# Idle matrix products on TensorE ahead of the transposes, the attention units and the layer-0 expert loop, with the waits that time them

A Trainium2 kernel in raw Bass, reviewed for correctness before it was run.

## The reference

~~~python
import numpy as np
import jax
import jax.numpy as jnp
def _softmax(x, axis=-1):
    return jax.nn.softmax(x, axis=axis)
def _gelu(x):
    return jax.nn.gelu(x, approximate=True)
def _silu(x):
    return jax.nn.silu(x)
def _sigmoid(x):
    return jax.nn.sigmoid(x)
def _layernorm(x, axis=-1, eps=1e-05):
    m = jnp.mean(x, axis=axis, keepdims=True)
    v = jnp.var(x, axis=axis, keepdims=True)
    return (x - m) / jnp.sqrt(v + eps)
def _scatter_add(tgt, idx, src, axis=0):
    return tgt.at[idx].add(src)
def _segment_sum(src, seg, n):
    return jax.ops.segment_sum(src, seg, n)
kernel_name = 'mk_sandwich_d2_jaxref_r8_42716a'
def setup_inputs(seed: int=0):
    np.random.seed(seed)
    _w = jnp.asarray
    def _L0_attn_setup():
        import jax, jax.numpy as jnp
        import numpy as np
        D_MODEL = 256
        N_HEADS = 16
        HEAD_DIM = D_MODEL // N_HEADS
        B, T = (2, 256)
        key = jax.random.key(seed)
        ks = jax.random.split(key, 9)
        s = 0.02
        x = jax.random.normal(ks[0], (B, T, D_MODEL), dtype=jnp.float32)
        Wq = jax.random.normal(ks[1], (N_HEADS, D_MODEL, HEAD_DIM), dtype=jnp.float32) * s
        bq = jax.random.normal(ks[2], (N_HEADS, HEAD_DIM), dtype=jnp.float32) * s
        Wk = jax.random.normal(ks[3], (N_HEADS, D_MODEL, HEAD_DIM), dtype=jnp.float32) * s
        bk = jax.random.normal(ks[4], (N_HEADS, HEAD_DIM), dtype=jnp.float32) * s
        Wv = jax.random.normal(ks[5], (N_HEADS, D_MODEL, HEAD_DIM), dtype=jnp.float32) * s
        bv = jax.random.normal(ks[6], (N_HEADS, HEAD_DIM), dtype=jnp.float32) * s
        Wo = jax.random.normal(ks[7], (D_MODEL, D_MODEL), dtype=jnp.float32) * s
        bo = jax.random.normal(ks[8], (D_MODEL,), dtype=jnp.float32) * s
        return {'x': x, 'Wq': Wq, 'bq': bq, 'Wk': Wk, 'bk': bk, 'Wv': Wv, 'bv': bv, 'Wo': Wo, 'bo': bo}
    _L0_attn_in = _L0_attn_setup()
    def _L0_ffn_setup():
        import jax, jax.numpy as jnp
        import numpy as np
        B, S, H = (1, 64, 256)
        I = 192
        E = 32
        K = 4
        SCALE = 1.8
        key = jax.random.key(seed)
        ks = jax.random.split(key, 9)
        init = lambda k, shape: jax.random.normal(k, shape, jnp.float32) * (1.0 / np.sqrt(shape[-1]))
        return {'x': jax.random.normal(ks[0], (B, S, H), jnp.float32), 'router_w': init(ks[1], (E, H)), 'router_b': jnp.zeros((E,), jnp.float32), 'gate_w': init(ks[2], (E, I, H)), 'up_w': init(ks[3], (E, I, H)), 'down_w': init(ks[4], (E, H, I)), 'shared_gate_w': init(ks[5], (I, H)), 'shared_up_w': init(ks[6], (I, H)), 'shared_down_w': init(ks[7], (H, I))}
    _L0_ffn_in = _L0_ffn_setup()
    def _L1_attn_setup():
        import jax, jax.numpy as jnp
        import numpy as np
        D_MODEL = 256
        NUM_HEADS = 16
        D_K = D_MODEL // NUM_HEADS
        SEQ = 256
        BATCH = 2
        THETA = 10000.0
        def _rope_tables(seq_len, d_k, theta, dtype):
            pos = jnp.arange(seq_len, dtype=dtype)[:, None]
            inv = theta ** (-(jnp.arange(0, d_k, 2, dtype=dtype) / d_k))
            ang = pos * inv
            sin = jnp.repeat(jnp.sin(ang), 2, axis=1)
            cos = jnp.repeat(jnp.cos(ang), 2, axis=1)
            return (sin, cos)
        def _apply_rope(x, sin, cos):
            xp = x.reshape(x.shape[:-1] + (x.shape[-1] // 2, 2))
            swapped = jnp.stack((-xp[..., 1], xp[..., 0]), axis=-1).reshape(x.shape)
            return x * cos + swapped * sin
        key = jax.random.key(seed)
        ks = jax.random.split(key, 5)
        s = 1.0 / np.sqrt(D_MODEL)
        return {'x': jax.random.normal(ks[0], (BATCH, SEQ, D_MODEL), jnp.float32), 'wq': jax.random.normal(ks[1], (D_MODEL, D_MODEL), jnp.float32) * s, 'wk': jax.random.normal(ks[2], (D_MODEL, D_MODEL), jnp.float32) * s, 'wv': jax.random.normal(ks[3], (D_MODEL, D_MODEL), jnp.float32) * s, 'wo': jax.random.normal(ks[4], (D_MODEL, D_MODEL), jnp.float32) * s}
    _L1_attn_in = _L1_attn_setup()
    def _L1_ffn_setup():
        import jax, jax.numpy as jnp
        import numpy as np
        B, S, H = (2, 256, 256)
        E, K, F = (32, 4, 176)
        FS = 704
        EPS = 1e-06
        CAP = 128
        key = jax.random.key(seed)
        ks = jax.random.split(key, 10)
        s = 0.02
        return {'hidden_states': jax.random.normal(ks[0], (B, S, H), jnp.float32), 'w_norm': 1.0 + 0.02 * jax.random.normal(ks[1], (H,), jnp.float32), 'w_router': s * jax.random.normal(ks[2], (H, E), jnp.float32), 'w_gate': s * jax.random.normal(ks[3], (E, H, F), jnp.float32), 'w_up': s * jax.random.normal(ks[4], (E, H, F), jnp.float32), 'w_down': s * jax.random.normal(ks[5], (E, F, H), jnp.float32), 'sw_gate': s * jax.random.normal(ks[6], (H, FS), jnp.float32), 'sw_up': s * jax.random.normal(ks[7], (H, FS), jnp.float32), 'sw_down': s * jax.random.normal(ks[8], (FS, H), jnp.float32), 'w_shared_gate': s * jax.random.normal(ks[9], (H, 1), jnp.float32)}
    _L1_ffn_in = _L1_ffn_setup()
    _d = {'L0_attn_x': _L0_attn_in['x'], 'L0_attn_Wq': _L0_attn_in['Wq'], 'L0_attn_bq': _L0_attn_in['bq'], 'L0_attn_Wk': _L0_attn_in['Wk'], 'L0_attn_bk': _L0_attn_in['bk'], 'L0_attn_Wv': _L0_attn_in['Wv'], 'L0_attn_bv': _L0_attn_in['bv'], 'L0_attn_Wo': _L0_attn_in['Wo'], 'L0_attn_bo': _L0_attn_in['bo'], 'L0_ffn_router_w': _L0_ffn_in['router_w'], 'L0_ffn_router_b': _L0_ffn_in['router_b'], 'L0_ffn_gate_w': _L0_ffn_in['gate_w'], 'L0_ffn_up_w': _L0_ffn_in['up_w'], 'L0_ffn_down_w': _L0_ffn_in['down_w'], 'L0_ffn_shared_gate_w': _L0_ffn_in['shared_gate_w'], 'L0_ffn_shared_up_w': _L0_ffn_in['shared_up_w'], 'L0_ffn_shared_down_w': _L0_ffn_in['shared_down_w'], 'L1_attn_wq': _L1_attn_in['wq'], 'L1_attn_wk': _L1_attn_in['wk'], 'L1_attn_wv': _L1_attn_in['wv'], 'L1_attn_wo': _L1_attn_in['wo'], 'L1_ffn_w_norm': _L1_ffn_in['w_norm'], 'L1_ffn_w_router': _L1_ffn_in['w_router'], 'L1_ffn_w_gate': _L1_ffn_in['w_gate'], 'L1_ffn_w_up': _L1_ffn_in['w_up'], 'L1_ffn_w_down': _L1_ffn_in['w_down'], 'L1_ffn_sw_gate': _L1_ffn_in['sw_gate'], 'L1_ffn_sw_up': _L1_ffn_in['sw_up'], 'L1_ffn_sw_down': _L1_ffn_in['sw_down'], 'L1_ffn_w_shared_gate': _L1_ffn_in['w_shared_gate']}
    _x0 = _d['L0_attn_x']
    _d['L0_attn_x'] = jax.random.normal(jax.random.fold_in(jax.random.key(seed), 1), (1, 1024, 256), dtype=_x0.dtype)
    del _x0
    return _d
def reference(L0_attn_x, L0_attn_Wq, L0_attn_bq, L0_attn_Wk, L0_attn_bk, L0_attn_Wv, L0_attn_bv, L0_attn_Wo, L0_attn_bo, L0_ffn_router_w, L0_ffn_router_b, L0_ffn_gate_w, L0_ffn_up_w, L0_ffn_down_w, L0_ffn_shared_gate_w, L0_ffn_shared_up_w, L0_ffn_shared_down_w, L1_attn_wq, L1_attn_wk, L1_attn_wv, L1_attn_wo, L1_ffn_w_norm, L1_ffn_w_router, L1_ffn_w_gate, L1_ffn_w_up, L1_ffn_w_down, L1_ffn_sw_gate, L1_ffn_sw_up, L1_ffn_sw_down, L1_ffn_w_shared_gate):
    def _L0_attn_ref(x, Wq, bq, Wk, bk, Wv, bv, Wo, bo):
        import jax, jax.numpy as jnp
        import numpy as np
        D_MODEL = 256
        N_HEADS = 16
        HEAD_DIM = D_MODEL // N_HEADS
        B, T = (2, 256)
        Bn, Tn, C = x.shape
        H, _, D = Wq.shape
        scale = D ** (-0.5)
        q = jnp.einsum('btc,hcd->bhtd', x, Wq) + bq[None, :, None, :]
        k = jnp.einsum('btc,hcd->bhtd', x, Wk) + bk[None, :, None, :]
        v = jnp.einsum('btc,hcd->bhtd', x, Wv) + bv[None, :, None, :]
        scores = jnp.einsum('bhtd,bhsd->bhts', q, k) * scale
        neg = jnp.finfo(scores.dtype).min
        causal = jnp.triu(jnp.full((Tn, Tn), neg, dtype=scores.dtype), k=1)
        probs = jax.nn.softmax(scores + causal, axis=-1)
        y = jnp.einsum('bhts,bhsd->bhtd', probs, v)
        y = y.transpose(0, 2, 1, 3).reshape(Bn, Tn, H * D)
        return y @ Wo + bo
    def _L0_ffn_ref(x, router_w, router_b, gate_w, up_w, down_w, shared_gate_w, shared_up_w, shared_down_w):
        import jax, jax.numpy as jnp
        import numpy as np
        B, S, H = (1, 64, 256)
        I = 192
        E = 32
        K = 4
        SCALE = 1.8
        b, s, h = x.shape
        xf = x.reshape(-1, h).astype(jnp.float32)
        logits = xf @ router_w.T + router_b
        top_vals, top_idx = jax.lax.top_k(logits, K)
        rw = jax.nn.softmax(top_vals, axis=-1) * SCALE
        combine = jnp.einsum('tke,tk->te', jax.nn.one_hot(top_idx, E, dtype=xf.dtype), rw)
        g = jax.nn.silu(jnp.einsum('th,eih->tei', xf, gate_w))
        u = jnp.einsum('th,eih->tei', xf, up_w)
        routed = jnp.einsum('tei,ehi,te->th', g * u, down_w, combine)
        sg = jax.nn.silu(xf @ shared_gate_w.T)
        su = xf @ shared_up_w.T
        shared = sg * su @ shared_down_w.T
        return (routed + shared).reshape(b, s, h)
    def _L1_attn_ref(x, wq, wk, wv, wo):
        import jax, jax.numpy as jnp
        import numpy as np
        D_MODEL = 256
        NUM_HEADS = 16
        D_K = D_MODEL // NUM_HEADS
        SEQ = 256
        BATCH = 2
        THETA = 10000.0
        def _rope_tables(seq_len, d_k, theta, dtype):
            pos = jnp.arange(seq_len, dtype=dtype)[:, None]
            inv = theta ** (-(jnp.arange(0, d_k, 2, dtype=dtype) / d_k))
            ang = pos * inv
            sin = jnp.repeat(jnp.sin(ang), 2, axis=1)
            cos = jnp.repeat(jnp.cos(ang), 2, axis=1)
            return (sin, cos)
        def _apply_rope(x, sin, cos):
            xp = x.reshape(x.shape[:-1] + (x.shape[-1] // 2, 2))
            swapped = jnp.stack((-xp[..., 1], xp[..., 0]), axis=-1).reshape(x.shape)
            return x * cos + swapped * sin
        B, S, D = x.shape
        H, dk = (NUM_HEADS, D_K)
        q = jnp.einsum('bsd,hkd->bhsk', x, wq.reshape(H, dk, D))
        k = jnp.einsum('bsd,hkd->bhsk', x, wk.reshape(H, dk, D))
        v = jnp.einsum('bsd,hkd->bhsk', x, wv.reshape(H, dk, D))
        sin, cos = _rope_tables(S, dk, THETA, x.dtype)
        q = _apply_rope(q, sin, cos)
        k = _apply_rope(k, sin, cos)
        scores = jnp.einsum('bhqk,bhsk->bhqs', q, k) / jnp.sqrt(jnp.asarray(dk, x.dtype))
        causal = jnp.triu(jnp.ones((S, S), dtype=bool), k=1)
        scores = jnp.where(causal, -jnp.inf, scores)
        attn = jax.nn.softmax(scores, axis=-1)
        out = jnp.einsum('bhqs,bhsv->bqhv', attn, v).reshape(B, S, H * dk)
        return jnp.einsum('bsf,df->bsd', out, wo)
    def _L1_ffn_ref(hidden_states, w_norm, w_router, w_gate, w_up, w_down, sw_gate, sw_up, sw_down, w_shared_gate):
        import jax, jax.numpy as jnp
        import numpy as np
        B, S, H = (2, 256, 256)
        E, K, F = (32, 4, 176)
        FS = 704
        EPS = 1e-06
        CAP = 128
        inp = hidden_states
        xf = inp.astype(jnp.float32)
        var = jnp.mean(xf * xf, axis=-1, keepdims=True)
        x = (w_norm * (xf * jax.lax.rsqrt(var + EPS))).astype(inp.dtype)
        Bq, Sq, Hq = x.shape
        x = x.reshape(-1, Hq)
        T = Bq * Sq
        logits = x @ w_router
        probs = jax.nn.softmax(logits.astype(jnp.float32), axis=-1)
        w_topk, sel = jax.lax.top_k(probs, K)
        w_topk = w_topk.astype(x.dtype)
        flat_e = sel.reshape(-1)
        order = jnp.argsort(flat_e)
        sorted_e = flat_e[order]
        counts = jnp.zeros((E,), jnp.int32).at[flat_e].add(1)
        starts = jnp.cumsum(counts) - counts
        pos = jnp.arange(T * K) - starts[sorted_e]
        tok = order // K
        valid = pos < CAP
        dest = jnp.where(valid, pos, CAP)
        buf = jnp.zeros((E, CAP + 1, Hq), x.dtype).at[sorted_e, dest].set(x[tok])
        buf = buf[:, :CAP]
        g = jnp.einsum('ech,ehf->ecf', buf, w_gate)
        u = jnp.einsum('ech,ehf->ecf', buf, w_up)
        y = jnp.einsum('ecf,efh->ech', jax.nn.silu(g) * u, w_down)
        wv = w_topk.reshape(-1)[order] * valid.astype(x.dtype)
        gath = y[sorted_e, jnp.minimum(pos, CAP - 1)]
        out = jnp.zeros((T, Hq), x.dtype).at[tok].add(gath * wv[:, None])
        sh = jax.nn.silu(x @ sw_gate) * (x @ sw_up) @ sw_down
        sh = jax.nn.sigmoid(x @ w_shared_gate) * sh
        out = out + sh
        return inp + out.reshape(Bq, Sq, Hq)
    x = L0_attn_x
    x = x + _layernorm(_L0_attn_ref(_layernorm(x, axis=-1), L0_attn_Wq, L0_attn_bq, L0_attn_Wk, L0_attn_bk, L0_attn_Wv, L0_attn_bv, L0_attn_Wo, L0_attn_bo), axis=-1)
    x = x + _layernorm(_L0_ffn_ref(_layernorm(x, axis=-1), L0_ffn_router_w, L0_ffn_router_b, L0_ffn_gate_w, L0_ffn_up_w, L0_ffn_down_w, L0_ffn_shared_gate_w, L0_ffn_shared_up_w, L0_ffn_shared_down_w), axis=-1)
    x = x + _layernorm(_L1_attn_ref(_layernorm(x, axis=-1), L1_attn_wq, L1_attn_wk, L1_attn_wv, L1_attn_wo), axis=-1)
    x = x + _layernorm(_L1_ffn_ref(_layernorm(x, axis=-1), L1_ffn_w_norm, L1_ffn_w_router, L1_ffn_w_gate, L1_ffn_w_up, L1_ffn_w_down, L1_ffn_sw_gate, L1_ffn_sw_up, L1_ffn_sw_down, L1_ffn_w_shared_gate), axis=-1)
    return x
_drawn_inputs = setup_inputs
def setup_inputs(seed=0):
    import zlib
    import numpy as np
    out = dict(_drawn_inputs(seed))
    spreads = {'L0_ffn_router_b': (0.0, 0.1)}
    factors = {'L0_attn_bq': 5.406,
     'L0_attn_bk': 8.0,
     'L1_ffn_w_norm': 8.0,
     'L1_ffn_w_router': 8.0,
     'L1_ffn_w_gate': 8.0,
     'L1_ffn_w_up': 8.0,
     'L1_ffn_w_down': 8.0,
     'L1_ffn_sw_gate': 8.0,
     'L1_ffn_sw_up': 8.0,
     'L1_ffn_sw_down': 8.0,
     'L1_ffn_w_shared_gate': 8.0}
    for name, (base, spread) in spreads.items():
        noise = np.random.default_rng([zlib.crc32(name.encode()), seed]).standard_normal(out[name].shape)
        drawn = base * np.exp(spread * noise) if base else spread * noise
        out[name] = jnp.asarray(drawn.astype(out[name].dtype))
    for name, factor in factors.items():
        out[name] = (out[name] * factor).astype(out[name].dtype)
    return out
~~~

## The kernel before

This version passed the check below.

Parts that the change does not touch are left out, as marked.

~~~python
import numpy as np
import concourse.bass as bass
from concourse import mybir
from contextlib import ExitStack
F32 = mybir.dt.float32
BF16 = mybir.dt.bfloat16
I32 = mybir.dt.int32
U32 = mybir.dt.uint32
ALU = mybir.AluOpType
ACT = mybir.ActivationFunctionType
AX = mybir.AxisListType
P = 128
T = 1024
NT = T // P
D = 256
KD = D // P
H = 16
DH = D // H
HG = 4
NG = H // HG
CH = 512
NC = T // CH
TPC = CH // P
E = 32
K = 4
SCALE = DH ** -0.5
LN_EPS = 1e-5
RMS_EPS = 1e-6
BIG = 1.0e30
SKIP = float(1 << 20)
CAP = 128
PARTS = 3
Q_PARTS = (0, 0, 0, 1, 1, 1, 2)
K_PARTS = (0, 1, 2, 0, 1, 2, 0)
HM = H // KD
NPROD = 7
KQ = NPROD * DH
NSH = 2
KX = KQ + NSH
GP = HG * DH
INTER = (192, 176)
SHARED = (192, 704)
HALF = P // 2
FULL = 1
SFULL = tuple(w // P for w in SHARED)
UPC = 2 * FULL + 1
EW = KD * UPC * P + D
TILES = (64, 32)
E0 = (0, TILES[0])
R0 = (0, TILES[0] // 4)
NR = (E, E + 1)
SLOT_TILES = ((0, 2), (2, NT))
RING = 4
SLOTS_AT = D
GATES_AT = D + K
TOKEN_AT = D + 2 * K
W = TOKEN_AT + 1
# ... lines 58 to 62 left out
STEPS = exp_steps()
NSTEP = len(STEPS)
# ... lines 65 to 73 left out
MAX_UNITS = max_units()
NMAX = len(MAX_UNITS)
CHUNK_UNITS = [sum(u[1] < TPC * (c + 1) for u in MAX_UNITS) for c in range(NC)]
RB = 3
PB = 3
OWN_RATE, NEXT_RATE = 4, (5, 4, 4, 4)
OWN_AHEAD, NEXT_AHEAD = 10, 10
ROWS_AT = (6, NSTEP - 2)
# ... lines 82 to 117 left out
SCHEDULE = schedule()
UNITS = [x for x in SCHEDULE if x[0] in ("max", "rows", "turn")]
UNIT_NO = {x: n for n, x in enumerate(UNITS)}
EMPTIED = [sum(y[0] != "rows" for y in UNITS[:n + 1]) for n in range(len(UNITS))]
ROWS_DONE = [sum(y[0] == "rows" for y in UNITS[:n + 1]) for n in range(len(UNITS))]
DIAGONAL = [b >= TPC * c for c, b in STEPS]
# ... lines 124 to 126 left out
NORMS = (("attention0a", TPC), ("attention0b", TPC), ("output0", NT), ("experts0", TPC), ("sum0", NT),
         ("attention1", TPC), ("output1", NT), ("experts1", NT), ("sum1", NT))
SCALED = {name: n + 1 for n, (name, _) in enumerate(NORMS)}
NORMED = {name: sum(t for _, t in NORMS[:n]) for n, (name, _) in enumerate(NORMS)}
DVE_PARTS = ((0, 0), (0, 1))
POOL_PARTS = ((1, 0), (1, 1))
TURNS = tuple(f"{x}{L}" for L in range(2) for x in ("a", "y", "f"))
# ... lines 134 to 146 left out
def build(nc, a, out):
    ctx = ExitStack()
    with ctx:
        sems = {}
        def S(name):
            if name not in sems:
                sems[name] = ctx.enter_context(nc.semaphore(name))
# ... lines 154 to 167 left out
        def sb(name, shape, dt=F32):
            return ctx.enter_context(nc.sbuf_tensor(name, shape, dt))
        slot_rows = [nc.dram_tensor(f"slot_rows{L}", (TILES[L] * P, W), F32).ap() for L in range(2)]
        acc = [[nc.dram_tensor(f"acc{L}_{x}", (T + P, D), F32).ap() for x in range(2)] for L in range(2)]
# ... lines 172 to 174 left out
        hb = sb("hb", [P, NT, D])
        identf = sb("identf", [P, P])
        identb = sb("identb", [P, P], BF16)
        mask_q = sb("mask_q", [P, P], BF16)
# ... lines 179 to 196 left out
        V = sb("V", [P, NT, H, 32])
# ... lines 198 to 202 left out
        QA = sb("QA", [P, H, T], BF16)
        KA = sb("KA", [P, H, T], BF16)
        X = sb("X", [P, 10240])
# ... lines 206 to 270 left out
        ps = ctx.enter_context(nc.psum_tensor("ps", [P, 8, CH], F32))
# ... lines 272 to 380 left out
                sp.dma_start(out.rearrange("(t p) d -> p t d", p=P)[:, n * TPC:(n + 1) * TPC, :],
                             xres[:, n * TPC:(n + 1) * TPC, :]).then_inc(S("out"), 16)
            sp.wait_ge(S("out"), 16 * NC)
        @block.gpsimd
        def _(pool):
            ch = Chain(pool, S("pool_own"))
            ch.step(pool.memset(empty[:, 0:TOKEN_AT], 0.0))
            ch.step(pool.iota(empty[:, TOKEN_AT:W].bitcast(I32), pattern=[[0, 1]], base=T, channel_multiplier=1))
            for i in range(NT):
                ch.step(pool.iota(xn[:, i, TOKEN_AT:W].bitcast(I32), pattern=[[0, 1]], base=i * P, channel_multiplier=1))
            ch.step(pool.iota(own_first[:, :], pattern=[[P, RING]], base=0, channel_multiplier=1,
                              allow_small_or_imprecise_dtypes=True))
            for t in (identf, identb, mask_q):
                ch.step(pool.memset(t[:, :], 0.0))
            for t in (before, ones, ones_row):
                ch.step(pool.memset(t[:, :], 1.0))
            ch.step(pool.memset(upto[:, :, :], 1.0))
            ch.step(pool.iota(iota_e[:, :], pattern=[[1, E]], base=0, channel_multiplier=0,
                              allow_small_or_imprecise_dtypes=True))
            ch.step(pool.iota(iota_t[:, :], pattern=[[1, TILES[0]]], base=0, channel_multiplier=0,
                              allow_small_or_imprecise_dtypes=True))
            ch.step(pool.iota(lev[:, :], pattern=[[P, NT]], base=0, channel_multiplier=0,
                              allow_small_or_imprecise_dtypes=True))
            ch.wait()
            pool.memset(empty[:, 0:1], 0.0).then_inc(S("empty"), 1)
            for t in (identf, identb):
                ch.step(pool.affine_select(out=t[:, :], in_=t[:, :], compare_op=ALU.not_equal, fill=1.0,
                                           base=0, pattern=[[-1, P]], channel_multiplier=1))
            ch.step(pool.affine_select(out=mask_q[:, :], in_=mask_q[:, :], compare_op=ALU.is_ge, fill=-BIG,
                                       base=0, pattern=[[-1, P]], channel_multiplier=1))
            ch.step(pool.affine_select(out=before[:, :], in_=before[:, :], compare_op=ALU.is_ge, fill=0.0,
                                       base=-1, pattern=[[1, P]], channel_multiplier=-1))
            for x in range(2):
                ch.step(pool.affine_select(out=upto[:, x, :], in_=upto[:, x, :], compare_op=ALU.is_ge, fill=0.0,
                                           base=x - 1, pattern=[[1, E]], channel_multiplier=-1))
            ch.wait()
            pool.memset(empty[:, 0:1], 0.0).then_inc(S("consts"), 1)
            pool.wait_ge(S("consts"), 1)
            for L in range(2):
                if L == 1:
                    pool.wait_ge(S("e_down"), TILES[0])
                    pool.wait_ge(S("e_seen"), TILES[0])
                for m in range(KD):
                    if L == 1:
                        if m == 0:
                            pool.wait_ge(S("rope"), 32)
                        for j in range(2):
                            n = 2 * m + j
                            pool.wait_ge(S(f"qk_sb{L}"), (n + 1) * NC)
                            if m == 1:
                                pool.wait_ge(S("roped"), n - 1)
                            pool.tensor_tensor(by_rows(by_cos[:, j, :]), qkf(m, j), by_rows(cos_t[:, :]), ALU.mult)\
                                .then_inc(S("by_cos"), 1)
                    for part in (1, 2):
                        for j in range(2):
                            if (m, j) in POOL_PARTS:
                                take_part(pool, L, m, j, part)
                if L == 1:
                    pool.wait_ge(S("roped"), 2 * KD)
                ch.link(pool.memset(V[:, :, :, DH + 1:], 0.0))
                pool.memset(V[:, :, :, DH:DH + 1], 1.0).then_inc(S(f"v_pad{L}"), 1)
                for st in range(NG * NSTEP):
                    c, b = STEPS[st % NSTEP]
                    if not DIAGONAL[st % NSTEP]:
                        continue
                    off = b * P - c * CH
                    block_p = probs[:, st % PB, :, off:off + P]
                    pool.wait_ge(S(f"exp{L}"), 2 * st + 2)
                    pool.affine_select(out=block_p, in_=block_p, compare_op=ALU.is_ge, fill=0.0, base=0,
                                       pattern=[[0, HG], [1, P]], channel_multiplier=-1).then_inc(S(f"masked{L}"), 1)
                pool.wait_ge(S(f"slots_empty{L}"), 16 * TILES[L] // 8)
                for i in range(NT):
                    for c, (t0, _) in enumerate(SLOT_TILES):
                        if i == t0:
                            pool.wait_ge(S(f"slot_no{L}"), 2 * (c + 1))
                    for k in range(K):
                        n = i * K + k
                        pool.indirect_dma_start(
                            out=slot_rows[L], out_offset=bass.IndirectOffsetOnAxis(ap=slot_i[:, n:n + 1], axis=0),
                            in_=xn[:, i, :], in_offset=None, bounds_check=TILES[L] * P - 1, oob_is_err=False)\
                            .then_inc(S(f"scattered{L}"), 16)
                def add_rows(blk, r):
                    i = blk * RING + r
                    pool.wait_ge(S("e_sb"), E0[L] + i + 1)
                    pool.tensor_tensor(pause[:, r:r + 1], empty[:, 0:1], empty[:, 1:2], ALU.add).then_inc(S("e_seen"), 1)
                    pool.wait_ge(S(f"acc_start{L}"), 16 * 3)
                    pool.indirect_dma_start(
                        out=acc[L][r % 2], out_offset=bass.IndirectOffsetOnAxis(ap=token[:, r:r + 1], axis=0),
                        in_=erows[:, r % 2, :], in_offset=None,
                        compute_op=ALU.add).then_inc(S(f"added_{r % 2}"), 16)
                for r in range(RING):
                    add_rows(0, r)
                with pool.Fori(1, TILES[L] // RING) as blk:
                    for r in range(RING):
                        add_rows(blk, r)
        @block.tensor
        def _(pe):
            pe.wait_ge(S("consts"), 1)
            def turn_out(tag, n):
                return S("xT_act" if n == 0 else "xT_dve"), turned(tag) + KD
            def transposes(tag, src, ready):
                for n in range(NC):
                    pe.wait_ge(*ready[n])
                    for k in range(KD):
                        for i in range(TPC):
                            mm = pe.transpose(ps[:, KD * n + k, i * P:(i + 1) * P],
                                              src[:, TPC * n + i, k * P:(k + 1) * P], identf[:, :])
                        mm.then_inc(S("turned"), 1)
            for L in range(2):
                first = NORMED["attention0a" if L == 0 else "attention1"]
                transposes(f"a{L}", xn, [(S("normed"), first + TPC),
                                         (S("normed"), first + NT) if L == 0 else (S("normed_dve"), NT)])
                pe.wait_ge(S(f"w_qkv{L}"), 16)
                u = 0
                for m in range(KD):
                    for j in range(2):
                        for n in range(NC):
                            if m == 0:
                                pe.wait_ge(*turn_out(f"a{L}", n))
                            if u >= 4:
                                pe.wait_ge(S(f"qk_sb{L}"), u - 3)
                            for k in range(KD):
                                mm = pe.matmul(ps[:, 4 + u % 4, :], w_qkv[:, j, k, m * P:(m + 1) * P],
                                               xT[:, k, n * CH:(n + 1) * CH], start=(k == 0), stop=(k == KD - 1))
                            mm.then_inc(S(f"qk_ps{L}"), 1)
                            u += 1
                if L == 0:
                    pe.wait_ge(S("bias_qkv"), 32)
                for i in range(NT):
                    pe.wait_ge(S(f"qk_sb{L}"), 5 + i // 2)
                    dst = ps[:, 4 + i // 2, i % 2 * D:(i % 2 + 1) * D]
                    for k in range(KD):
                        mm = pe.matmul(dst, xT[:, k, i * P:(i + 1) * P], w_qkv[:, 2, k, :],
                                       start=(k == 0), stop=(k == KD - 1 and L == 1))
                    if L == 0:
                        mm = pe.matmul(dst, ones_row[:, :], bias_v[0:1, :], start=False, stop=True)
                    mm.then_inc(S(f"v_ps{L}"), 1)
                def unit(x):
                    n = UNIT_NO[x]
                    bank = n % RB
                    if n >= RB:
                        if UNITS[n - RB][0] == "rows":
                            pe.wait_ge(S(f"maxT{L}"), ROWS_DONE[n - RB])
                        else:
                            pe.wait_ge(S(f"unit_out{L}"), EMPTIED[n - RB])
                    if x[0] == "max":
                        _, g, u = x
                        _, i, h0, nh, s0, w = MAX_UNITS[u]
                        for j in range(nh):
                            h = HG * g + h0 + j
                            diag = s0 + w == (i + 1) * P
                            mm = pe.matmul(ps[:, bank, j * w:(j + 1) * w], QA[0:KQ, h, i * P:(i + 1) * P],
                                           KA[0:KQ, h, s0:s0 + w], start=True, stop=not diag)
                            if diag:
                                mm = pe.matmul(ps[:, bank, (j + 1) * w - P:(j + 1) * w], identb[:, :], mask_q[:, :],
                                               start=False, stop=True)
                    elif x[0] == "rows":
                        _, g, c = x
                        pe.wait_ge(S(f"neg_max{L}"), NC * g + c + 1)
                        for i in range(TPC):
                            mm = pe.matmul(ps[0:NSH * HG, bank, i * P:(i + 1) * P],
                                           nb[:, TPC * c + i, :, :].rearrange("p a h -> p (a h)"), identb[:, :],
                                           start=True, stop=True)
                    else:
                        pe.wait_ge(S(f"pv_sb{L}"), x[1] + 1)
                        for i in range(TPC):
                            mm = pe.transpose(ps[:, bank, i * P:(i + 1) * P], pv_sb[:, x[1] % 2, i * P:(i + 1) * P],
                                              identf[:, :])
                    mm.then_inc(S(f"unit{L}"), 1)
                def scores(st, p):
                    g, s = divmod(st, NSTEP)
                    c, b = STEPS[s]
                    off = max(0, b * P - c * CH)
                    if b == 0 and p == 0:
                        pe.wait_ge(S(f"max_rows{L}_{c}"), 16 * NSH * (g + 1))
                    if st >= 1:
                        pe.wait_ge(S(f"exp{L}"), 2 * st + p - 1)
                    for x in range(2):
                        h = HG * g + 2 * p + x
                        mm = pe.matmul(ps[:, 4 + 2 * p + x, off:CH], KA[0:KX, h, b * P:(b + 1) * P],
                                       QA[0:KX, h, c * CH + off:(c + 1) * CH], start=True, stop=True)
                    mm.then_inc(S(f"sc{L}"), 1)
                def weigh(st):
                    g, s = divmod(st, NSTEP)
                    c, b = STEPS[s]
                    off = max(0, b * P - c * CH)
                    n = NC * g + c
                    pe.wait_ge(S(f"exp{L}"), 2 * st + 2)
                    if DIAGONAL[s]:
                        pe.wait_ge(S(f"masked{L}"), masked_steps(st))
                    if b == 0 and n >= 1:
                        pe.wait_ge(S(f"pv_sb{L}"), n)
                    for x in range(HG):
                        mm = pe.matmul(ps[32 * x:32 * x + 32, RB, off:CH], V[:, b, HG * g + x, :],
                                       probs[:, st % PB, x, off:CH], start=(b == 0), stop=(b == TPC * (c + 1) - 1))
                    mm.then_inc(S(f"pv{L}"), 1)
                for x in SCHEDULE:
                    if x[0] == "max" and x[2] == 0:
                        pe.wait_ge(S(f"qa_rows{L}_{x[1]}"), 16 * 2 * NPROD)
                    if x == ("score", 0, 0):
                        pe.wait_ge(S(f"v_sb{L}"), NT)
                        pe.wait_ge(S(f"v_pad{L}"), 1)
                        pe.wait_ge(S(f"k_ones{L}"), 16 * NSH)
                    if x[0] == "score":
                        scores(*x[1:])
                    elif x[0] == "weigh":
                        weigh(x[1])
                    else:
                        unit(x)
                units_out = (S(f"unit_out{L}"), EMPTIED[-1])
                transposes(f"y{L}", y, [units_out] * NC)
                pe.wait_ge(S(f"w_o{L}"), 16)
                pe.wait_ge(S(f"exp{L}"), 2 * NSTEP * NG)
                if L == 0:
                    pe.wait_ge(S("bias_o"), 48)
                for i in range(NT):
                    if i % TPC == 0:
                        pe.wait_ge(*turn_out(f"y{L}", i // TPC))
                    dst = ps[:, 4 + i // 2, i % 2 * D:(i % 2 + 1) * D]
                    for k in range(KD):
                        mm = pe.matmul(dst, xT[:, k, i * P:(i + 1) * P], w_o[:, k, :],
                                       start=(k == 0), stop=(k == KD - 1 and L == 1))
                    if L == 0:
                        mm = pe.matmul(dst, ones_row[:, :], bias_o[0:1, :], start=False, stop=True)
                    mm.then_inc(S(f"attn_proj{L}"), 1)
                transposes(f"f{L}", xn, [(S("normed"), NORMED["experts0"] + TPC), (S("normed_dve"), TPC)] if L == 0
                           else [(S("xn_f1"), TPC), (S("xn_f1"), NT)])
                pe.wait_ge(S(f"w_router{L}"), 16)
                for i in range(NT):
                    if i % TPC == 0:
                        pe.wait_ge(*turn_out(f"f{L}", i // TPC))
                    for k in range(KD):
                        mm = pe.matmul(ps[:, 4 + i // TPC, i % TPC * NR[L]:(i % TPC + 1) * NR[L]],
                                       xT[:, k, i * P:(i + 1) * P], w_rt[:, k, 0:NR[L]],
                                       start=(k == 0), stop=(k == KD - 1))
                    if i % TPC == TPC - 1:
                        mm.then_inc(S(f"logits_ps{L}"), 1)
                pe.wait_ge(S(f"w_shared{L}"), 48)
                srest, erest = SHARED[L] - SFULL[L] * P, INTER[L] - P
                nsc = SFULL[L] + 1
                def shared_up(u):
                    n, j = divmod(u, nsc)
                    if u >= 2:
                        pe.wait_ge(S(f"s_act{L}"), u - 1)
                    for x in range(2 if j < SFULL[L] else 1):
                        col = (x * SFULL[L] + j if j < SFULL[L] else 2 * SFULL[L]) * P
                        for k in range(KD):
                            mm = pe.matmul(ps[:, 2 * (u % 2) + x, :], w_sgu[:, k, col:col + P],
                                           xT[:, k, n * CH:(n + 1) * CH], start=(k == 0), stop=(k == KD - 1))
                    mm.then_inc(S(f"s_gu{L}"), 1)
                shared_up(0)
                if L == 1:
                    shared_up(1)
                pe.wait_ge(S(f"picked{L}"), NC)
                if L == 0:
                    for j in range(NT):
                        mm = pe.matmul(ps[0:E, 5, 0:1], picked[:, j, :], ones[:, 0:1], start=(j == 0), stop=(j == NT - 1))
                    mm.then_inc(S("counts"), 1)
                for i in range(NT):
                    for j in range(i + 1):
                        mm = pe.matmul(ps[:, 4, i * E:(i + 1) * E], (ones if j < i else before)[:, :],
                                       picked[:, j, :], start=(j == 0), stop=(j == i))
                mm.then_inc(S(f"ranks{L}"), 1)
                if L == 0:
                    pe.wait_ge(S("upto_n"), 1)
                    pe.matmul(ps[:, 5, E:3 * E], ones[0:E, :], upto_n[:, :], start=True, stop=True)\
                      .then_inc(S("begins"), 1)
                    shared_up(1)
                for u in range(2, nsc * NC):
                    shared_up(u)
                actv = acts[:, 0:nsc * T].rearrange("p (c t) -> p c t", c=nsc)
                for i in range(NT):
                    pe.wait_ge(S(f"s_act{L}"), nsc * (i // TPC + 1))
                    if i >= 2:
                        pe.wait_ge(S(f"sh_sb{L}"), i - 1)
                    for j in range(nsc):
                        rows_j = P if j < SFULL[L] else srest
                        mm = pe.matmul(ps[:, 6 + i % 2, 0:D], actv[0:rows_j, j, i * P:(i + 1) * P],
                                       w_sdn[0:rows_j, j, :], start=(j == 0), stop=(j == nsc - 1))
                    mm.then_inc(S(f"sh_down{L}"), 1)
                def e_transpose(blk, r, first):
                    i = blk * RING + r
                    pe.wait_ge(S(f"rows_{r}"), 16 * (R0[L] + blk + 1))
                    if not (first and r < 2):
                        pe.wait_ge(S("rowsT"), E0[L] + i - 1)
                    for k in range(KD):
                        mm = pe.transpose(ps[:, r % 2, k * P:(k + 1) * P], rows[:, r, k * P:(k + 1) * P], identf[:, :])
                    mm.then_inc(S("e_tr"), 1)
                def e_up(blk, r, first):
                    i = blk * RING + r
                    pe.wait_ge(S("rowsT"), E0[L] + i + 1)
                    pe.wait_ge(S(f"w_ex_{r}"), 16 * (R0[L] + blk + 1))
                    if not (first and r < 2):
                        pe.wait_ge(S("e_act"), 2 * (E0[L] + i - 1))
                    for m in range(UPC):
                        for k in range(KD):
                            col = (k * UPC + m) * P
                            mm = pe.matmul(ps[:, 2 + r % 2, m * P:(m + 1) * P], w_ex[:, r, col:col + P],
                                           rowsT[:, r % 2, k, :], start=(k == 0), stop=(k == KD - 1))
                    mm.then_inc(S("e_up"), 1)
                def e_down(blk, r, first):
                    i = blk * RING + r
                    pe.wait_ge(S("e_act"), 2 * (E0[L] + i) + 2)
                    pe.wait_ge(S(f"w_rest_{r}"), 16 * (R0[L] + blk + 1))
                    if not (first and r < 2):
                        pe.wait_ge(S("e_sb"), E0[L] + i - 1)
                    pe.matmul(ps[:, 4 + r % 2, 0:D], eact[:, r % 2, 0:P], w_ex[:, r, KD * UPC * P:EW],
                              start=True, stop=False)
                    mm = pe.matmul(ps[:, 4 + r % 2, 0:D], eact[0:erest, r % 2, P:2 * P], w_rest[0:erest, r, :],
                                   start=False, stop=True)
                    mm.then_inc(S("e_down"), 1)
                def e_block(blk, first, last):
                    for r in range(RING):
                        if not (last and r == RING - 1):
                            e_transpose(blk + (r + 1) // RING, (r + 1) % RING, first and r + 1 < RING)
                        e_up(blk, r, first)
                        if not (first and r == 0):
                            e_down(blk + (-1 if r == 0 else 0), (r - 1) % RING, first)
                pe.wait_ge(S(f"dest_done{L}"), 1)
                pe.wait_ge(S(f"s_act{L}"), nsc * NC)
                pe.wait_ge(S(f"sh_sb{L}"), NT)
                e_transpose(0, 0, True)
                e_block(0, True, False)
                with pe.Fori(1, TILES[L] // RING - 1) as blk:
                    e_block(blk, False, False)
                e_block(TILES[L] // RING - 1, False, True)
                e_down(TILES[L] // RING - 1, RING - 1, False)
        @block.scalar
        def _(act):
            for L in range(2):
                def xT_copy(tag):
                    for k in range(KD):
                        act.wait_ge(S("turned"), NC * turned(tag) + k + 1)
                        nc.scalar.activation(xT[:, k, 0:CH], ps[:, k, :], ACT.Copy).then_inc(S("xT_act"), 1)
                def norm(i, dst, src):
                    nc.scalar.activation(dst, src, ACT.Identity, bias=shift[:, i:i + 1], scale=rstd[:, i:i + 1])\
                      .then_inc(S("normed"), 1)
                for n in range(NC if L == 0 else 1):
                    act.wait_ge(S("scaled"), SCALED["attention0a"] + n if L == 0 else SCALED["attention1"])
                    for i in range(TPC * n, TPC * (n + 1)):
                        norm(i, xn[:, i, 0:D], xres[:, i, :])
                xT_copy(f"a{L}")
                if L == 0:
                    act.wait_ge(S("bias_qkv"), 32)
                if L == 1:
                    act.wait_ge(S("summed0"), NC)
                def qk_out(m):
                    for j in range(2):
                        for n in range(NC):
                            u = (m * 2 + j) * NC + n
                            act.wait_ge(S(f"qk_ps{L}"), u + 1)
                            dst = qkf(m, j)[:, 2 * n:2 * n + 2, :]
                            src = by_rows(ps[:, 4 + u % 4, :])
                            if L == 0:
                                ins = nc.scalar.activation(dst, src, ACT.Identity, bias=bias_qk[:, j, m:m + 1])
                            else:
                                ins = nc.scalar.activation(dst, src, ACT.Copy)
                            ins.then_inc(S(f"qk_sb{L}"), 1)
                def split(m, part):
                    for j in range(2):
                        n = 2 * m + j
                        if part == 0 and L == 0:
                            act.wait_ge(S(f"qk_sb{L}"), (n + 1) * NC)
                        if part == 0 and L == 1:
                            act.wait_ge(S("roped"), n + 1)
                        if part == 1:
                            act.wait_ge(*left(L, m, j, 1))
                        nc.scalar.activation(by_rows(part_of(m, j, part)), qkf(m, j), ACT.Copy)\
                          .then_inc(S(f"parts_p{part + 1}_{L}"), 1)
                qk_out(0)
                if L == 0:
                    split(0, 0)
                qk_out(1)
                if L == 1:
                    split(0, 0)
                split(0, 1)
                split(1, 0)
                split(1, 1)
                if L == 1:
                    act.wait_ge(S("roped"), 2 * KD)
                for i in range(NT):
                    act.wait_ge(S(f"v_ps{L}"), i // 2 * 2 + 2)
                    nc.scalar.activation(V[:, i, :, 0:DH],
                                         ps[:, 4 + i // 2, i % 2 * D:(i % 2 + 1) * D].rearrange("p (h d) -> p h d", h=H),
                                         ACT.Copy).then_inc(S(f"v_sb{L}"), 1)
                def exps(st, p):
                    c, b = STEPS[st % NSTEP]
                    off = max(0, b * P - c * CH)
                    act.wait_ge(S(f"sc{L}"), 2 * st + p + 1)
                    if p == 0 and st >= PB:
                        act.wait_ge(S(f"pv{L}"), st - PB + 1)
                    nc.scalar.activation(probs[:, st % PB, 2 * p:2 * p + 2, off:CH], ps[:, 4 + 2 * p:6 + 2 * p, off:CH],
                                         ACT.Exp, scale=SCALE).then_inc(S(f"exp{L}"), 1)
                def pv_copy(n):
                    g, c = divmod(n, NC)
                    act.wait_ge(S(f"pv{L}"), NSTEP * g + (TPC if c == 0 else NSTEP))
                    if n >= 2:
                        act.wait_ge(S(f"unit{L}"), UNIT_NO[("turn", n - 2)] + 1)
                    nc.scalar.activation(pv_sb[:, n % 2, :], ps[:, RB, :], ACT.Copy).then_inc(S(f"pv_sb{L}"), 1)
                for x in SCHEDULE:
                    if x[0] == "score":
                        exps(*x[1:])
                    elif x[0] == "rows":
                        _, g, c = x
                        act.wait_ge(S(f"unit{L}"), UNIT_NO[x] + 1)
                        if g >= 1:
                            act.wait_ge(S(f"max_rows{L}_{c}"), 16 * NSH * g)
                        nc.scalar.activation(mT[:, c * CH:(c + 1) * CH], ps[0:NSH * HG, UNIT_NO[x] % RB, :],
                                             ACT.Copy).then_inc(S(f"maxT{L}"), 1)
                        if g == 0:
                            act.wait_ge(S(f"maxT{L}"), c + 1)
                            max_rows(act, L, 0, c)
                    elif x[0] == "weigh":
                        g, s = divmod(x[1], NSTEP)
                        if s in (TPC - 1, NSTEP - 1):
                            pv_copy(NC * g + (s == NSTEP - 1))
                xT_copy(f"y{L}")
                act.wait_ge(S("scaled"), SCALED[f"output{L}"])
                for i in range(NT):
                    norm(i, hb[:, i, :], ps[:, 4 + i // 2, i % 2 * D:(i % 2 + 1) * D])
                act.wait_ge(S("scaled"), SCALED[f"experts{L}"])
                for i in range(TPC if L == 0 else NT):
                    norm(i, xn[:, i, 0:D] if L == 0 else hb[:, i, :], xres[:, i, :])
                xT_copy(f"f{L}")
                srest, erest = SHARED[L] - SFULL[L] * P, INTER[L] - P
                nsc = SFULL[L] + 1
                act.wait_ge(S(f"less_top{L}"), 1 + L)
                nc.scalar.activation(gate[:, :, :], gate[:, :, :], ACT.Exp).then_inc(S(f"gate_exp{L}"), 1)
                if L == 1:
                    nc.scalar.activation(gall[:, :, :], gall[:, :, :], ACT.Exp).then_inc(S(f"gate_exp{L}"), 1)
# ... lines 811 to 855 left out
                for r in range(RING):
                    rows_in(0, r)
                e_tile(0, 0, True)
                e_block(0, True, False)
                with act.Fori(1, TILES[L] // RING - 1) as blk:
                    e_block(blk, False, False)
                e_block(TILES[L] // RING - 1, False, True)
                act.wait_ge(S("scaled"), SCALED[f"sum{L}"])
                for i in range(NT):
                    norm(i, shout[:, i, :], shout[:, i, :])
        @block.vector
        def _(dve):
# ... lines 868 to 890 left out
            def add_normed(stage, src, last=False):
                for i in range(NT):
                    dve.wait_ge(S("normed"), NORMED[stage] + i + 1)
                    ins = v.tensor_tensor(xres[:, i, :], xres[:, i, :], src[:, i, :], ALU.add)
                    if last:
# ... lines 896 to 914 left out
            for L in range(2):
# ... lines 916 to 973 left out
                scales(0, NT)
                add_normed(f"output{L}", hb)
                if L == 0:
                    norm_second_half()
                if L == 1:
# ... lines 979 to 982 left out
                    for i in range(NT):
                        dve.wait_ge(S("normed"), NORMED["experts1"] + i + 1)
                        v.scalar_tensor_tensor(xn[:, i, 0:D], hb[:, i, :], msq[:, i:i + 1], w_nm[:, :],
                                               ALU.mult, ALU.mult).then_inc(S("xn_f1"), 1)
# ... lines 987 to 1135 left out
                last = TILES[L] // RING - 1
                e_block(0, True, False)
                with dve.Fori(1, last) as blk:
                    e_block(blk, False, False)
                e_block(last, False, True)
                e_out(last, RING - 1, False)
                for n, tiles in enumerate(halves):
# ... lines 1143 to 1151 left out
def kernel(**inputs):
# ... lines 1153 to 1193 left out
    d["cos"] = np.tile(np.repeat(np.cos(ang).T, HG, axis=0), (2, 1)).astype(np.float32)
    d["sin"] = np.tile(np.repeat((np.sin(ang) * sign).T, HG, axis=0), (2, 1)).astype(np.float32)
    nc = bacc.Bacc("TRN2", target_bir_lowering=False, num_devices=1)
    arrays, args = {}, {}
    for name, x in d.items():
        x = np.ascontiguousarray(x)
        arrays[f"in_{name}"] = x
        args[name] = nc.dram_tensor(f"in_{name}", x.shape, mybir.dt.from_np(x.dtype), kind="ExternalInput").ap()
    out = nc.dram_tensor("out_x", (T, D), F32, kind="ExternalOutput").ap()
# ... lines 1203 to 1206 left out
~~~

## The change

The change keeps the PE array busy just before its dense phases, so that its clock gate is already released when the useful products start. A helper, `idle_products`, issues identity products into a PSUM bank that is free at each of its four call sites. Waits on `normed` and on `scattered0` place the bursts late enough to end close to the real work. The results of these products are never read.

~~~diff
--- before.py
+++ after.py
@@ -485,10 +485,16 @@
                         for i in range(TPC):
                             mm = pe.transpose(ps[:, KD * n + k, i * P:(i + 1) * P],
                                               src[:, TPC * n + i, k * P:(k + 1) * P], identf[:, :])
                         mm.then_inc(S("turned"), 1)
+            def idle_products(n):
+                for _ in range(n):
+                    pe.matmul(ps[:, KD + 1, 0:P], identf[:, :], identf[:, :], start=True, stop=True)
             for L in range(2):
                 first = NORMED["attention0a" if L == 0 else "attention1"]
+                if L == 1:
+                    pe.wait_ge(S("normed"), NORMED["sum0"] + NT)
+                    idle_products(24)
                 transposes(f"a{L}", xn, [(S("normed"), first + TPC),
                                          (S("normed"), first + NT) if L == 0 else (S("normed_dve"), NT)])
                 pe.wait_ge(S(f"w_qkv{L}"), 16)
                 u = 0
@@ -514,8 +520,9 @@
                                        start=(k == 0), stop=(k == KD - 1 and L == 1))
                     if L == 0:
                         mm = pe.matmul(dst, ones_row[:, :], bias_v[0:1, :], start=False, stop=True)
                     mm.then_inc(S(f"v_ps{L}"), 1)
+                idle_products(20)
                 def unit(x):
                     n = UNIT_NO[x]
                     bank = n % RB
                     if n >= RB:
@@ -602,8 +609,10 @@
                                        start=(k == 0), stop=(k == KD - 1 and L == 1))
                     if L == 0:
                         mm = pe.matmul(dst, ones_row[:, :], bias_o[0:1, :], start=False, stop=True)
                     mm.then_inc(S(f"attn_proj{L}"), 1)
+                pe.wait_ge(S("normed"), NORMED[f"output{L}"] + NT)
+                idle_products(24)
                 transposes(f"f{L}", xn, [(S("normed"), NORMED["experts0"] + TPC), (S("normed_dve"), TPC)] if L == 0
                            else [(S("xn_f1"), TPC), (S("xn_f1"), NT)])
                 pe.wait_ge(S(f"w_router{L}"), 16)
                 for i in range(NT):
@@ -698,8 +707,11 @@
                             e_down(blk + (-1 if r == 0 else 0), (r - 1) % RING, first)
                 pe.wait_ge(S(f"dest_done{L}"), 1)
                 pe.wait_ge(S(f"s_act{L}"), nsc * NC)
                 pe.wait_ge(S(f"sh_sb{L}"), NT)
+                if L == 0:
+                    pe.wait_ge(S("scattered0"), 16 * 26)
+                    idle_products(36)
                 e_transpose(0, 0, True)
                 e_block(0, True, False)
                 with pe.Fori(1, TILES[L] // RING - 1) as blk:
                     e_block(blk, False, False)
~~~

## The check

The check is the build for the chip, then a run in the instruction-level simulator with its race detector on. The run must end, and the outputs must be finite and agree with the reference within bounds. The ways it can end:

A. it passes
B. a data race: two accesses to the same memory (SBUF, PSUM or DRAM) that nothing orders, a PSUM bank conflict among them
C. a semaphore race: a wait that different increments can meet, or an increment or clear that is not ordered with a wait and can change what the wait sees
D. deadlock or hang: instructions wait on each other for ever, whether the build finds the cycle, the simulator stops, or the run times out
E. NaN or inf turns up in an output or on the way
F. wrong values: finite, but they differ from the reference by more than the check allows
G. a read of memory that was never written or still holds another tile's data, or an access out of bounds
H. the build refuses the kernel: no space, an operand or instruction that the hardware rules do not allow, or a check of the builder such as low-precision accumulation
I. the chip stops the program with an error

## The review, before the run

**Target bank.** `idle_products` writes `ps[:, KD + 1, 0:P]`. With KD = 2 that is bank 3, columns 0 to 127, on all partitions. Each call site needs bank 3 drained beforehand and cleanly overwritten afterwards.

- **Start of layer 1.** Bank 3 last held layer-0 `e_up` output (`ps[:, 2 + r % 2, ...]`). The final `e_down` waits for `e_act` at `2 * (E0[L] + i) + 2`, the full layer-0 count, so its readers have finished. The `a1` transposes overwrite it next, on PE.
- **After the V projections.** The `a{L}` transposes used banks 0 to 3. The m == 0 loop waits on `turn_out(a, 1)`, which is `xT_dve` at `turned + KD`, so bank 3 has been read. The q, k and v products use banks 4 to 7. The next user is `weigh`, whose b == 0 product has `start=True` and off = 0 over the whole bank.
- **After the output projection.** `turn_out(y, 1)` was waited for at i = 4, so bank 3 is free. The `f{L}` transposes overwrite it.
- **Before the experts.** In layer 0 nsc = 2. Odd `shared_up` trips have j = 1 and write only x = 0, which is bank 2. Bank 3 was last used by the `f0` transposes and drained at the router. `e_up(0, 1, True)` then starts fresh with `start=True`.

No accumulation group is open in bank 3 at any site, and every idle product has `start=True, stop=True`. Repeated writes by PE stay in order, because the Trainium skill's TensorE page says matmuls start and complete in program order. Later increments on `turned`, `pv` and `e_up` therefore cover the unsignalled products.

**Operands.** `identf` is a finite fp32 constant behind `pe.wait_ge(S("consts"), 1)`. The output is 128 fp32 columns, within one bank. No numerics change.

**`normed` waits.** Only ACT's `norm` increments it, in order. The counts behind the prefix sums are 4, 4, 8, 4, 8, 4, 8, 8, 8.
- `NORMED["sum0"] + NT` is 28, below the old wait of 32 at the same place.
- `NORMED["output0"] + NT` is 16, below the 20 needed by `f0`.
- `NORMED["output1"] + NT` is 40. ACT reaches it before the `experts1` norms that feed `xn_f1`.

None of these norms needs the PE work that follows, so there is no cycle.

**`scattered0` wait.** This is the new `pe.wait_ge(S("scattered0"), 16 * 26)`. Pool issues NT * K = 32 indirect DMAs, each with `.then_inc(S(f"scattered{L}"), 16)`. Its only waits in the loop are on `slot_no`, at i = 0 and i = 2, and no DMA waits for an earlier one. From i = 2 onward, 24 scatters go out with nothing between them, so the semaphore can climb to 512 with many in flight.

The threshold 416 is not the full count. It can be met by scatters 0 to 25, by a set containing 27 but not 25, or by partial counts from several transfers. The Trainium skill's DMA page says that DMA engines finish independently and that transfers in flight sharing one semaphore can fill each other's count. The wait is thus not tied to a definite set of increments.

The rest of the kernel avoids this. DMA semaphores are split by slot (`rows_{r}`, `w_ex_{r}`, `added_{r % 2}`, `max_rows{L}_{c}`, `qa_rows{L}_{g}`), while single-engine ones such as `neg_max` share a count. Visible waits on grouped DMAs take the whole sum, such as 48 for `w_shared` and `16 * 3` for `acc_start`.

The wait guards no data: the idle products read only `identf`, and nothing in the change alters how the expert rows are ordered. Values would be right and the wait would end, since all 32 scatters signal. A detector that judges the wait itself should still object. The remaining doubt is whether it treats one Pool queue as completing in order.

**Least trusted place:** the partial count `16 * 26` on `scattered0`.

Chances: A 0.29, B 0.04, C 0.60, D 0.02, E 0.01, F 0.01, G 0.01, H 0.015, I 0.005.

Forecast: C

## The result

The version failed with a semaphore race.

~~~text
SemaphoreRace: PE (I-2565) waits for semaphore $169 scattered0 >= 416, which can be met by Pool (I-703) (incremented it to 16), Pool (I-706) (incremented it to 32), Pool (I-709) (incremented it to 48), Pool (I-712) (incremented it to 64), Pool (I-715) (incremented it to 80), Pool (I-718) (incremented it to 96), Pool (I-721) (incremented it to 112), Pool (I-724) (incremented it to 128), Pool (I-728) (incremented it to 144), Pool (I-731) (incremented it to 160), Pool (I-734) (incremented it to 176), Pool (I-737) (incremented it to 192), Pool (I-740) (incremented it to 208), Pool (I-743) (incremented it to 224), Pool (I-746) (incremented it to 240), Pool (I-749) (incremented it to 256), Pool (I-752) (incremented it to 272), Pool (I-755) (incremented it to 288), Pool (I-758) (incremented it to 304), Pool (I-761) (incremented it to 320), Pool (I-764) (incremented it to 336), Pool (I-767) (incremented it to 352), Pool (I-770) (incremented it to 368), Pool (I-773) (incremented it to 384), Pool (I-776) (incremented it to 400), Pool (I-779) (incremented it to 416) and also by Pool (I-721) (incremented it to 112), Pool (I-724) (incremented it to 128), Pool (I-728) (incremented it to 144), Pool (I-731) (incremented it to 160), Pool (I-734) (incremented it to 176), Pool (I-737) (incremented  [cut]
~~~

## The repair

A later version passed the same check. Against the failing version:

~~~diff
--- before.py
+++ after.py
@@ -703,20 +703,19 @@
                         if not (last and r == RING - 1):
                             e_transpose(blk + (r + 1) // RING, (r + 1) % RING, first and r + 1 < RING)
                         e_up(blk, r, first)
                         if not (first and r == 0):
                             e_down(blk + (-1 if r == 0 else 0), (r - 1) % RING, first)
                 pe.wait_ge(S(f"dest_done{L}"), 1)
                 pe.wait_ge(S(f"s_act{L}"), nsc * NC)
                 pe.wait_ge(S(f"sh_sb{L}"), NT)
                 if L == 0:
-                    pe.wait_ge(S("scattered0"), 16 * 26)
-                    idle_products(36)
+                    idle_products(72)
                 e_transpose(0, 0, True)
                 e_block(0, True, False)
                 with pe.Fori(1, TILES[L] // RING - 1) as blk:
                     e_block(blk, False, False)
                 e_block(TILES[L] // RING - 1, False, True)
                 e_down(TILES[L] // RING - 1, RING - 1, False)
         @block.scalar
         def _(act):
             for L in range(2):
~~~

## Why

**The fault.** One added line matters, `pe.wait_ge(S("scattered0"), 16 * 26)`, together with the semaphore it names. GpSimd increments that semaphore from `pool.indirect_dma_start(...)`, ending in `.then_inc(S(f"scattered{L}"), 16)`. The loop runs NT = 8 by K = 4 trips, so 32 scatters each add 16, for a total of 512. The wait asks for 416, which is 26 of the 32.

The scatters do not wait for one another. The only wait inside the loop is `pool.wait_ge(S(f"slot_no{L}"), 2 * (c + 1))`, at i = 0 and i = 2. It concerns the slot numbers and not the completion of an earlier scatter. Many scatters can therefore be in flight on one semaphore, and the order in which they finish is not fixed. Any 26 of them bring it to 416.

The message shows this. Its first list has 26 entries, from I-703 (16) to I-779 (416), which are the first 26 scatters in issue order. The printed steps between instruction numbers are three, except for four between I-724 and I-728. I-724 is the eighth entry, so I-728 is the ninth. That is i = 2, k = 0, where the extra `slot_no` wait stands.

The second list starts at I-721, the seventh entry, with 112. The six earlier scatters are left out. From the seventh to the thirty-second there are again 26 scatters, which is the same 416. The message is cut before the end of this list, so its last entry is counted from the loop and not read. I-721 and I-724 were issued before the `slot_no` wait at i = 2, so that wait does not tidy up the sets either.

The wait therefore does not say which scatters have finished, and the detector reported it although no data depends on the answer.

**The repair.** The line that removes the fault is the deleted `pe.wait_ge(S("scattered0"), 16 * 26)`. With it gone, PE no longer waits on a part of the `scattered0` sum.

This is a cure and not a silencing. The wait protected nothing: `idle_products` reads only `identf`, its bank is drained by earlier waits, and its results are never read. The first real step after it, `e_transpose(0, 0, True)`, has its own wait on `rows_0`. The version before the change had no such PE wait and passed, as did the repaired version.

The change from `idle_products(36)` to `idle_products(72)` has nothing to do with the race. It alters only how long the burst lasts. The other three bursts and the two added `normed` waits stay in the passing version, so they were not at fault. In the lines shown, `normed` is incremented only by ACT's `norm`, on one in-order engine.

Waiting for the full sum, `16 * 32`, would also name one definite set, since only all 32 scatters reach 512. That variant is not run, and it would start the burst later than 26 scatters would.

**Not settled.** No timing is shown, so whether 36 or 72 idle products, with or without the wait, keep the PE clock up until the expert loop is unknown. The lines in which ACT loads the expert rows after the scatters are left out, so their ordering is known only from the passing runs.

## On a chip

In this kernel the early or late passing of the wait would only move the burst of idle products in time, since the code after it reads `identf` and takes the expert rows behind its own waits; no wrong value follows from the code shown. The hazard itself is real: the Trainium skill's page on DMA says that transfers in flight on one semaphore can fill each other's count, so a wait of this form that guarded data could let stale bytes through. No chip run is shown.

## The review in hindsight

The review named the fault and the letter. The deciding step was to count the increments against the threshold: "The threshold 416 is not the full count", with 32 scatters of 16 making 512 and nothing ordering one after another. It then looked for a second set that reaches the same value, "a set containing 27 but not 25", and the tool's two lists are also two such sets, though its second leaves out the first six scatters.

It also kept two questions apart. "The wait guards no data" closed the data race, and the semaphore race was still judged on the wait alone. The doubt it left, whether the detector "treats one Pool queue as completing in order", is answered by the message: it does not order these DMAs by their issuing queue.

The checks of bank 3 and of the `normed` sums stand: the passing version keeps the bank and both `normed` waits, and apart from the deleted wait changes only the length of the last burst.

## What to carry to other kernels

When a change adds a wait on a DMA semaphore, count all increments that can be in flight on it. If the threshold is only a part of them and nothing orders the DMAs, different sets can meet it, even when one engine's queue issued them all. Wait for a sum that only one set can reach, give separate groups their own semaphores and wait for a group's whole sum, or drop the wait if it guards nothing. The race detector objected to such a wait here although only timing hung on it.
